# A change to a kernel

A Trainium2 kernel in Tile. Each change is traced through the code before it is run; then its result is given, and at the end why.

## The inputs

From the reference program:

~~~python
kernel_name = 'mk_gnn_resnorm_d4_gnn_r32_69cb88'
~~~

The reference program's inputs, by name, type and shape:

~~~text
x: float32 [3125, 128]
src: int32 [103125]
dst: int32 [103125]
edge_weight: float32 [103125]
L0_gnn_weight: float32 [128, 128]
L0_gnn_b: float32 [128]
L1_gnn_W: float32 [128, 128]
L1_gnn_att_src: float32 [4, 32]
L1_gnn_att_dst: float32 [4, 32]
L1_gnn_gat_bias: float32 [128]
L1_gnn_skip_W: float32 [128, 128]
L1_gnn_skip_b: float32 [128]
L1_gnn_ln_g: float32 [128]
L1_gnn_ln_b: float32 [128]
L2_gnn_Wq: float32 [128, 128]
L2_gnn_Wk: float32 [128, 128]
L2_gnn_Wv: float32 [128, 128]
L2_gnn_Wo: float32 [128, 128]
L3_gnn_w1_l: float32 [128, 256]
L3_gnn_w1_r: float32 [128, 256]
L3_gnn_b1: float32 [256]
L3_gnn_w2_l: float32 [256, 128]
L3_gnn_w2_r: float32 [256, 128]
L3_gnn_b2: float32 [128]
~~~

## The kernel

This version passes the check below. Parts that the changes do not touch are left out, as marked.

~~~python
from contextlib import ExitStack
import concourse.bass as bass
from concourse import mybir
from concourse.masks import make_identity
from concourse._compat import with_exitstack
F32 = mybir.dt.float32
BF16 = mybir.dt.bfloat16
F16 = mybir.dt.float16
F32R = mybir.dt.float32r
I32 = mybir.dt.int32
AF = mybir.ActivationFunctionType
OP = mybir.AluOpType
AX = mybir.AxisListType
PSUM = bass.MemoryType.PSUM
P = 128
N = 3125
NB = 25
NP = NB * P
NF = N // P
NR = N - NF * P
E = 103125
# ... lines 22 to 28 left out
H, C = 4, 32
# ... lines 30 to 34 left out
):
    nc = tc.nc
    cst = ctx.enter_context(tc.tile_pool(name="cst", bufs=1))
# ... lines 38 to 41 left out
    ident = cst.tile([P, P], F32, name="ident")
# ... lines 43 to 55 left out
    def after_all(d, those):
        for e in those:
            info = mybir.DependencyInfo(mybir.DependencyClass.Sync, mybir.DependencyReason.DATA)
            tc.add_manual_dep(d.ins, e.ins.name, info, reason="additions to the table")
    with ExitStack() as st:
        ep = st.enter_context(tc.tile_pool(name="ep", bufs=1))
# ... lines 62 to 70 left out
        rest = E - full
# ... lines 72 to 102 left out
        g_row = row("g_row", l1_g, P)
        b_row = row("b_row", l1_b, P)
# ... lines 105 to 159 left out
    def copy(o, i):
        evac[0] ^= 1
        if evac[0]:
            nc.scalar.copy(o, i)
        else:
            nc.vector.tensor_copy(o, i)
    def transposed(ps, o, i):
        for b0, n in GB:
# ... lines 168 to 172 left out
        for b0, n in GB:
# ... lines 174 to 181 left out
        for b0, n in GB:
# ... lines 183 to 191 left out
    def layer_norm(o, i):
        with tc.tile_pool(name="ln", bufs=1) as lp:
            bs = lp.tile([P, NB, 6], F32, name="bs")
            mv = lp.tile([P, NB, 2], F32, name="mv")
# ... lines 196 to 199 left out
            sd = lp.tile([P, NB], F32, name="sd")
# ... lines 201 to 205 left out
    with ExitStack() as st:
        fp = st.enter_context(tc.tile_pool(name="fp0", bufs=1))
        cp = st.enter_context(tc.tile_pool(name="cp0", bufs=2))
        ps = st.enter_context(tc.tile_pool(name="ps0", bufs=1, space=PSUM))
        ap = st.enter_context(tc.tile_pool(name="ap0", bufs=1, space=PSUM))
        xT = fp.tile([P, NP], F32, name="xT")
# ... lines 212 to 228 left out
    with ExitStack() as st:
        lp = st.enter_context(tc.tile_pool(name="lp1", bufs=1))
        asr = lp.tile([P, H, NP], F32, name="asr")
        adc = lp.tile([P, NB, H], F32, name="adc")
        with tc.tile_pool(name="fp1", bufs=1) as fp, tc.tile_pool(name="ps1", bufs=4, space=PSUM) as ps:
            xT = fp.tile([P, NP], F32, name="xT")
# ... lines 235 to 250 left out
        cp = st.enter_context(tc.tile_pool(name="cp1", bufs=2))
        sp = st.enter_context(tc.tile_pool(name="sp1", bufs=3))
        ps = st.enter_context(tc.tile_pool(name="ps1b", bufs=4, space=PSUM))
# ... lines 254 to 320 left out
    with ExitStack() as st:
        lp = st.enter_context(tc.tile_pool(name="lp2", bufs=1))
        qT = lp.tile([P, NP], F32, name="qT")
        kT = lp.tile([P, NP], F32, name="kT")
        with tc.tile_pool(name="fp2", bufs=1) as fp, tc.tile_pool(name="ps2", bufs=4, space=PSUM) as ps:
            xT = fp.tile([P, NP], F32, name="xT")
# ... lines 327 to 332 left out
        cp = st.enter_context(tc.tile_pool(name="cp2", bufs=2))
        sp = st.enter_context(tc.tile_pool(name="sp2", bufs=3))
        ps = st.enter_context(tc.tile_pool(name="ps2b", bufs=3, space=PSUM))
        ss = st.enter_context(tc.tile_pool(name="ss2", bufs=3, space=PSUM))
        ap = st.enter_context(tc.tile_pool(name="ap2", bufs=2, space=PSUM))
        for i in range(NB):
# ... lines 339 to 357 left out
            nc.vector.reciprocal(z, z)
            acc = ap.tile([P, 512], F32, name="acc")
            ct = cp.tile([P, NB, P], F32, name="ct")
            for b0, n in GB:
                tr = ps.tile([P, 512], F32, name="tr")
                for k in range(n):
                    nc.tensor.transpose(tr[:, k * P : (k + 1) * P], cc[:, (b0 + k) * P : (b0 + k + 1) * P], ident)
                copy(ct[:, b0 : b0 + n, :].rearrange("p b d -> p (b d)"), tr[:, : n * P])
            nc.sync.dma_start(ctd[:, :, i * P : (i + 1) * P].rearrange("b p d -> p b d"), ct)
            for b0, n in GB:
                tr = ps.tile([P, 512], F32, name="tr")
                for k in range(n):
                    nc.tensor.transpose(tr[:, k * P : (k + 1) * P], t[:, (b0 + k) * P : (b0 + k + 1) * P], ident)
                eT = sp.tile([P, 512], F32, name="eT")
# ... lines 372 to 378 left out
    with ExitStack() as st:
        fp = st.enter_context(tc.tile_pool(name="fp3", bufs=1))
        cp = st.enter_context(tc.tile_pool(name="cp3", bufs=3))
        ps = st.enter_context(tc.tile_pool(name="ps3", bufs=1, space=PSUM))
        ap = st.enter_context(tc.tile_pool(name="ap3", bufs=1, space=PSUM))
        rdeg = fp.tile([P, NB], F32, name="rdeg")
        nc.vector.tensor_scalar(rdeg, deg, 1.0, None, OP.max)
        nc.vector.reciprocal(rdeg, rdeg)
        rdr = fp.tile([P, NP], F32, name="rdr")
        for b0, n in GB:
            t = ps.tile([P, 512], F32, name="tr")
            for k in range(n):
                nc.tensor.transpose(t[:, k * P : (k + 1) * P], rdeg[:, b0 + k : b0 + k + 1].to_broadcast([P, P]), ident)
            copy(rdr[:, b0 * P : (b0 + n) * P], t[:, : n * P])
        def mean(o, i):
            acc = ap.tile([P, len(CH), 512], F32, name="acc")
            for b in range(NB):
                ct = cp.tile([P, NP], F32, name="ct")
                nc.sync.dma_start(ct, ctd[b])
                for k, (c, n) in enumerate(CH):
                    nc.tensor.matmul(acc[:, k, :n], i[:, b, :], ct[:, c : c + n], start=(b == 0), stop=(b == NB - 1))
            for k, (c, n) in enumerate(CH):
                nc.vector.tensor_tensor(o[:, c : c + n], acc[:, k, :n], rdr[:, c : c + n], OP.mult)
        xT = fp.tile([P, NP], F32, name="xT")
        transposed(ps, xT, x)
        aT = fp.tile([P, NP], F32, name="aT")
        mean(aT, x)
        uT = fp.tile([P, 2, NP], F32, name="uT")
        for f in range(2):
            for c, n in CH:
                t = ps.tile([P, 512], F32, name="tr")
                nc.tensor.matmul(t[:, :n], w1l[:, f * P : (f + 1) * P], aT[:, c : c + n], start=True, stop=False)
                nc.tensor.matmul(t[:, :n], w1r[:, f * P : (f + 1) * P], xT[:, c : c + n], start=False, stop=True)
                nc.scalar.activation(uT[:, f, c : c + n], t[:, :n], AF.Relu, bias=b1[:, f : f + 1])
        for b0, n in GB:
# ... lines 414 to 421 left out
        vT = fp.tile([P, NP], F32, name="vT")
# ... lines 423 to 434 left out
ER = 816
# ... lines 436 to 453 left out
QG = [(0, 12), (12, 13)]
GN = 13
LN = N - (NB - 1) * P
GT = [(0, 4), (4, 4), (8, 4), (12, 4), (16, 4), (20, 2), (22, 2), (24, 1)]
NE = N + 1
CN = [(c, min(512, NE - c)) for c in range(0, NE, 512)]
# ... lines 460 to 465 left out
):
    nc = tc.nc
    cst = ctx.enter_context(tc.tile_pool(name="f_cst", bufs=1))
# ... lines 469 to 472 left out
    ident = cst.tile([P, P], F32, name="f_ident")
    make_identity(nc, ident)
    ident_b = cst.tile([P, P], BF16, name="ident_b")
    nc.vector.tensor_copy(ident_b, ident)
    ones = cst.tile([P, P], F32, name="ones")
    nc.vector.memset(ones, 1.0)
# ... lines 479 to 484 left out
    def copy(o, i):
        rr[0] ^= 1
        if rr[0]:
            nc.scalar.copy(o, i)
        else:
            nc.vector.tensor_copy(o, i)
    def load(name, ap, shape):
        t = cst.tile(shape, F32, name=name)
        with tc.issue_after(x_load.ins):
# ... lines 494 to 499 left out
    def split3(pool, o, i, shape, name, room=None):
        nc.scalar.copy(o(0), i)
        t = pool.tile(room or shape, F32, name=name + "1")[:, 0 : shape[1]]
        nc.vector.tensor_tensor(t, i, o(0), OP.subtract)
        nc.scalar.copy(o(1), t)
        nc.vector.tensor_tensor(t, t, o(1), OP.subtract)
# ... lines 506 to 508 left out
    zero = ctx.enter_context(ExitStack())
    zps = zero.enter_context(tc.tile_pool(name="f_zps", bufs=1, space=PSUM))
    front = ctx.enter_context(ExitStack())
    kp = front.enter_context(tc.tile_pool(name="kp", bufs=2))
    op_ = front.enter_context(tc.tile_pool(name="f_oh", bufs=2))
    of_ = front.enter_context(tc.tile_pool(name="f_of", bufs=4))
    ep = front.enter_context(tc.tile_pool(name="f_ep", bufs=1))
    three = ctx.enter_context(ExitStack())
# ... lines 517 to 521 left out
    with ExitStack() as st:
# ... lines 523 to 527 left out
        rest = E - full * ER
        for t, v, pad, eng in ((dst_i, dst, 8000, nc.sync), (src_i, src, 0, nc.scalar), (w_f, ew, 0, nc.sync)):
# ... lines 530 to 533 left out
            eng.dma_start(t[full : full + 1, 0:rest], v[full * ER : E].rearrange("(p k) -> p k", p=1))
# ... lines 535 to 548 left out
        nc.vector.tensor_copy(diff[:, 0:1], ident[:, 0:1])
        nc.vector.tensor_tensor(diff[:, 1:], ident[:, 1:], ident[:, 0 : P - 1], OP.subtract)
# ... lines 551 to 577 left out
        nc.vector.tensor_tensor(less, wr[:, :, 0:RR], thr[:, :, None].to_broadcast([P, NG, RR]), OP.is_lt)
        cnt = ea.tile([P, NG], F32, name="cnt")
        nc.vector.tensor_reduce(cnt, less, AX.X, OP.add)
        nc.vector.tensor_tensor(cnt, cnt, wr[:, :, RR], OP.add)
        nc.vector.tensor_scalar(cnt, cnt, 1.0, 0.0, OP.subtract, OP.max)
# ... lines 583 to 585 left out
    for g in range(NG):
# ... lines 587 to 591 left out
        egs.append(eg)
    nc.gpsimd.memset(x[:, NF, :], 0.0)
    with tc.issue_after(td_store.ins):
        x_load = nc.sync.dma_start(x[:, 0:NF, :], x_in[0 : NF * P, :].rearrange("(b p) d -> p b d", p=P))
    nc.sync.dma_start(x[0:NR, NF, :], x_in[NF * P : N, :])
    def columns_of(g):
        eg = egs[g]
        kic = ep.tile([P, EW], F32, name="kic")
        nc.vector.tensor_scalar(
            kic.rearrange("p (a k) -> p a k", k=16), eg[:, :, 0, :], thr[:, g : g + 1], None, OP.subtract
# ... lines 602 to 608 left out
    def keys_of(kid, kic, wei):
# ... lines 610 to 615 left out
        for h in range(2):
            nc.tensor.transpose(t[:, h, :], kid[:, h * P : (h + 1) * P], ident)
            nc.tensor.transpose(t[:, 2 + h, :], kic[:, h * P : (h + 1) * P], ident)
        nc.scalar.copy(k_, t)
        t = cps.tile([P, 4, P], F32, name="t", tag="cw")
        for h in range(2):
            nc.tensor.transpose(t[:, h, :], wei[:, h * P : (h + 1) * P], ident)
        nc.scalar.activation(w_, t[:, 0:2, :], AF.Copy, scale=WS)
        def each(i, h):
            return i[:, h, :].rearrange("p (b w) -> p b w", w=BW)
        def pairs(i, h):
            return each(i, h)[:, :, :, None].to_broadcast([P, P // BW, BW, 2])
# ... lines 628 to 632 left out
        for h in range(2):
            nc.vector.tensor_tensor(each(wt, h), each(w_, h), w2[0][:, :, h, :, 0], OP.subtract)
# ... lines 635 to 637 left out
    def in_two(w_):
# ... lines 639 to 641 left out
        nc.gpsimd.tensor_scalar(u, u, WS, None, OP.subtract)
        nc.gpsimd.tensor_tensor(u, u, w_, OP.subtract)
# ... lines 644 to 657 left out
    g_row = row("f_g_row", l1_g, P)
    b_row = row("f_b_row", l1_b, P)
    att = cst.tile([P, 2 * H], F32, name="f_att")
    nc.gpsimd.memset(att, 0.0)
    for s, a in enumerate((l1_as, l1_ad)):
        for h in range(H):
            with tc.issue_after(x_load.ins):
# ... lines 665 to 680 left out
    for i in range(NL * WN, NP, 10):
        with tc.issue_after(x_load.ins):
            nc.sync.dma_start(wd[i : i + 10, :].rearrange("i k -> (i k)").rearrange("(p k) -> p k", p=P), none)
    def products_of_weights():
        nc.gpsimd.tensor_tensor(both, gb_row, sb_row, OP.add)
        tw = {}
        for name, w in (("l1", l1_wt), ("q", wqt), ("k", wkt), ("v", wvt)):
            t = zps.tile([P, P], F32, name="trw", tag="acc3")
            nc.tensor.transpose(t, w, ident)
# ... lines 690 to 700 left out
    def xw_of(b0, n):
        t = zps.tile([P, 512], F32, name="trx", tag="acc0")
        for k in range(n):
            nc.tensor.transpose(t[:, k * P : (k + 1) * P], x[:, b0 + k, :], ident)
        xT = ep.tile([P, 512], F32, name="f_xTb")
        nc.scalar.copy(xT[:, : n * P], t[:, : n * P])
        t = zps.tile([P, 512], F32, name="trx", tag="acc2")
        for k in range(n):
            nc.tensor.matmul(t[:, k * P : (k + 1) * P], xT[:, k * P : (k + 1) * P], l0_wt, start=True, stop=True)
# ... lines 710 to 712 left out
    def layer_norm(lp, o, i, blocks, scalar=False):
        b0, n = blocks
        bs = lp.tile([P, n, 6], F32, name="bs")
        mv = lp.tile([P, n, 2], F32, name="mv")
        for b in range(n):
            nc.vector.bn_stats(bs[:, b, :], i[:, b0 + b, :])
        for b in range(n):
            nc.vector.bn_aggr(mv[:, b, :], bs[:, b, :])
        sd = lp.tile([P, n], F32, name="sd")
        nc.vector.tensor_scalar(sd, mv[:, :, 1], EPS, None, OP.add)
        nc.scalar.activation(sd, sd, AF.Sqrt)
        nc.vector.reciprocal(sd, sd)
        if scalar:
            ms = lp.tile([P, n], F32, name="ms")
            nc.vector.scalar_tensor_tensor(ms, mv[:, :, 0], -1.0, sd, OP.mult, OP.mult)
            for b in range(n):
                nc.scalar.activation(
                    o[:, b0 + b, :], i[:, b0 + b, :], AF.Identity, bias=ms[:, b : b + 1], scale=sd[:, b : b + 1]
                )
            return
        for b in range(n):
            nc.vector.tensor_scalar(o[:, b0 + b, :], i[:, b0 + b, :], mv[:, b, 0:1], sd[:, b : b + 1], OP.subtract, OP.mult)
    def bias0(acc, n):
        for j in range(n):
            nc.tensor.matmul(acc[:, j, :], ones, l0_br, start=(j == 0), stop=False, skip_group_check=True)
    def adds0(pool, i, accs, blocks):
        b0, n = blocks
        steps = []
        for h in range(0, n, 10):
# ... lines 742 to 746 left out
            for j in range(h, h + m):
                steps.append(lambda j=j, a=cw[:, j - h, :]: nc.tensor.matmul(
# ... lines 749 to 751 left out
        return steps
# ... lines 753 to 762 left out
    sp = front.enter_context(tc.tile_pool(name="f_stg", bufs=2))
    SB = 2
    wv_ = wd.rearrange("(w i) (c d) -> w (i c) d", i=WN, d=P)
    def make(b):
# ... lines 767 to 773 left out
        def twos(k):
            k = k[:, b % 8, :, :, :].rearrange("p q w t -> p (q w) t")
            return k[:, :, None, :].to_broadcast([P, 2 * BW, P // 2, 2])
# ... lines 777 to 782 left out
        for o, k in ((ohd, kd2), (ohc, kc2)):
            for ww in some(0):
                nc.vector.tensor_tensor(
                    packed(o, ww), twos(k)[:, ww],
                    ramp.rearrange("p (a t) -> p a t", t=2)[:, None, :, :].to_broadcast(
# ... lines 788 to 792 left out
        for s in range(2):
# ... lines 794 to 796 left out
            wod.append(f)
# ... lines 798 to 810 left out
    with tc.issue_after(tip[0].ins), tc.issue_after(tip["keys"].ins):
# ... lines 812 to 814 left out
    for b in range(NBT):
# ... lines 816 to 818 left out
        if b % SB == 0:
            cs = sp.tile([P, NB, SB * BW * WN], BF16, name="cs")
            if b + SB == NBT:
                nc.gpsimd.memset(cs[:, :, ((SB - 1) * BW + LW) * WN :], 0.0)
        ws = sp.tile([P, BW, P], F32, name="ws")
        for k in range(0, nw, 4):
# ... lines 825 to 833 left out
            for j in range(4):
                for q in range(2):
                    w = q * BW + k + j
                    for s in range(2):
                        made = nc.tensor.matmul(
# ... lines 839 to 857 left out
        if b == NBT - 1:
            for i in range(0, ZA, 2):
                two = of_.tile([P, 2 * 8, P], F32, name="wod")
                for j in range(2):
                    nc.sync.dma_start(
                        two[:, j * 8 : j * 8 + NB - Z0, :].rearrange("p c d -> p (c d)"),
                        wd[(i + j) * P : (i + j + 1) * P, Z0 * P : NB * P],
                    )
                    extra.append((i + j, two[:, j * 8 : j * 8 + NB - Z0, :]))
# ... lines 867 to 874 left out
        if b == 2:
            with tc.issue_after(made.ins):
# ... lines 877 to 880 left out
            order = ExitStack()
# ... lines 882 to 890 left out
    for a, (b0, n) in zip(acc1, left):
# ... lines 892 to 900 left out
    i0 = (NBT - SB) * BW * WN
# ... lines 902 to 906 left out
    def turned(ps, xT, b0, n, tag="tr"):
        t = ps.tile([P, 512], F32, name="tr", tag=tag)
        for k in range(n):
            nc.tensor.transpose(t[:, k * P : (k + 1) * P], x[:, b0 + k, :], ident)
        copy(xT[:, b0 * P : (b0 + n) * P], t[:, : n * P])
    lp = ctx.enter_context(tc.tile_pool(name="f_p12", bufs=1))
    xT = lp.tile([P, NP], F32, name="f_xT")
    self_ = lp.tile([P, NB, H, C + 1], F32, name="self_")
    vo = self_.rearrange("p b h c -> p b (h c)")
    nq = lp.tile([P, NB], F32, name="nq")
# ... lines 917 to 922 stand in the diff
        due.append((now[0] + k, f))
    def step():
        todo = [f for k, f in due if k <= now[0]]
        due[:] = [(k, f) for k, f in due if k > now[0]]
        for f in todo:
            f()
        now[0] += 1
    def bank():
        return spare[-1]()
    def highest(sp, v, n):
        t = bank()
        nc.tensor.transpose(t[0:n, 0:P], v, ident)
        m = sp.tile([P, 1], F32, name="m_all")
        nc.vector.memset(m, 0.0)
        nc.vector.tensor_reduce(m[0:n, :], t[0:n, 0:P], AX.X, OP.max)
        d = sp.tile([P, 2 * H], F32, name="d_all")[:, 0:n]
        nc.vector.tensor_scalar(d, ident[:, 0:n], m[:, 0:1], None, OP.mult)
        return d
    def spread(d, n, o):
# ... lines 942 to 948 stand in the diff
            nc.vector.bn_stats(bs[:, b, :], i[:, i0 + b, :])
        for b in range(n):
# ... lines 951 to 961 stand in the diff
            nc.scalar.activation(
                o[:, i0 + b, :], i[:, i0 + b, :], AF.Identity, bias=ms[:, b : b + 1], scale=sd[:, b : b + 1]
            )
    def turn4(junk, b0, n):
        def one():
# ... lines 967 to 973 stand in the diff
            for k in range(m):
                b = b0 + k0 + k
                nc.tensor.matmul(t[:, 2 * k * P : 2 * (k + 1) * P], xT[:, b * P : (b + 1) * P], wyv, start=True, stop=True)
            def out_():
                for k in range(m):
                    b = b0 + k0 + k
                    nc.scalar.activation(
                        junk.tile([P, P], BF16, name="junk2"), t[:, 2 * k * P : (2 * k + 1) * P], AF.Square,
                        accum_out=nq[:, b : b + 1],
                    )
                nc.vector.tensor_copy(
# ... lines 985 to 1035 stand in the diff
        sa = l1.tile([P, NB, 2 * H], F32, name="sa")
        nas = l1.tile([P, NB, H], F32, name="nas")
        bas = l1.tile([P, NB, H], F32, name="bas")
        fa = l1.tile([P, 2, NB, H], F32, name="fa")
        fb = l1.tile([P, 2, NB, H], F32, name="fb")
        own1 = l1.tile([P, NB, H], F32, name="own1")
        km = l1.tile([P, H], F32, name="km")
        add_ = dram.tile([H, NP], F32, name="add_")
        nc.gpsimd.memset(vp[:, :, :, 0, V1 - 1 : V1], 1.0)
# ... lines 1045 to 1048 left out
        fp = st.enter_context(tc.tile_pool(name="f_fp1", bufs=2))
        cp = st.enter_context(tc.tile_pool(name="f_cp1", bufs=6))
        mp = st.enter_context(tc.tile_pool(name="f_mp1", bufs=6))
        dp = st.enter_context(tc.tile_pool(name="f_dp1", bufs=2))
        tail = ExitStack()
# ... lines 1054 to 1056 left out
        def scores1(g):
            b0, n = GB[g]
            tag = f"acc{min(g, 2) if b0 < Z0 else 1}"
            turned(zps, xT, b0, n, tag)
            t, a = (t8, b0) if b0 < Z0 else (zps.tile([P, 512], F32, name="tr_s", tag="acc0"), 0)
            for k in range(n):
                nc.tensor.matmul(
                    t[:, (a + k) * 2 * H : (a + k + 1) * 2 * H], xT[:, (b0 + k) * P : (b0 + k + 1) * P], watt,
# ... lines 1065 to 1069 left out
            nc.tensor.matmul(t[0:H, : n * P], watt[:, H:], xT[:, b0 * P : (b0 + n) * P], start=True, stop=True)
            ad = fp.tile([H, 512], F32, name="ad", bufs=1)
# ... lines 1072 to 1078 left out
        def factors(b0, n):
            b = slice(b0, b0 + n)
            kb = km[:, None, :].to_broadcast([P, n, H])
            ta = fp.tile([P, NB, H], F32, name="ta", bufs=1)[:, 0:n]
            nc.vector.tensor_tensor(ta, sa[:, b, 0:H], kb, OP.subtract)
            u = fp.tile([P, NB, H], F32, name="u", bufs=1)[:, 0:n]
            nc.vector.tensor_tensor(u, sa[:, b, H:], kb, OP.add)
            e = fp.tile([P, 2, NB, H], F32, name="e", bufs=1)[:, :, 0:n]
# ... lines 1087 to 1096 left out
        def values(b):
            n = min(2, NB - b)
            t = zps.tile([P, 2, P], F32, name="trw2", tag=f"acc{b // 2 % 2}")
            for k in range(n):
                nc.tensor.matmul(t[:, k, :], xT[:, (b + k) * P : (b + k + 1) * P], l1_wt, start=True, stop=True)
            h_ = t[:, 0:n].rearrange("p b (h c) -> p b h c", c=C)
            v = fp.tile([P, 2, H, 2 * F1], F32, name="v")[:, 0:n]
            for s in range(2):
                nc.vector.tensor_tensor(
                    v[:, :, :, s * F1 : s * F1 + C], h_, fa[:, s, b : b + n, :, None].to_broadcast([P, n, H, C]), OP.mult
                )
                nc.gpsimd.tensor_copy(v[:, :, :, s * F1 + C], fa[:, s, b : b + n])
            nc.gpsimd.tensor_tensor(
                self_[:, b : b + n, :, 0:C], v[:, :, :, 0:C], own1[:, b : b + n, :, None].to_broadcast([P, n, H, C]),
                OP.mult,
            )
            split3(fp, lambda s: vp[:, b : b + n, :, s, 0 : 2 * F1], v, [P, n, H, 2 * F1], "vs", [P, 2, H, 2 * F1])
            for k in range(n):
                nc.vector.tensor_scalar(
                    vp[:, b + k, :, :, 2 * F1 : 3 * F1], vp[:, b + k, :, :, F1 : 2 * F1], -1.0, None, OP.mult
                )
# ... lines 1118 to 1123 stand in the diff
                adr = dp.tile([P, GN * P], F32, name="adr")
                nc.sync.dma_start(
                    adr[:, : n * P],
                    bass.AP(tensor=add_.tensor, offset=add_.offset + h * NP + i0 * P, ap=[[0, P], [1, n * P]]),
                )
                adrs[g, h] = adr
            ct = cp.tile([P, GN * P], BF16, name="ct1")
# ... lines 1131 to 1144 stand in the diff
        keep = {}
        def top():
            heads(t8, 0, Z0)
            ex = fp.tile([P, H], F32, name="ex", bufs=1)
            nc.vector.tensor_reduce(ex, sa[:, 0:Z0, 0:H].rearrange("p b h -> p h b"), AX.X, OP.max)
            keep["d"] = highest(fp, ex, H)
        marks[7] = top
        marks[9] = lambda: (spread(keep["d"], H, km), factors(0, Z0))
        ready = 0
        for i in range(NB):
# ... lines 1155 to 1158 left out
            if i in (19, 21, 23):
                masks(*items[(i - 19) // 2])
            if i >= 13 and i % 2:
                values(ready)
                ready += 2
        tail.close()
        sp = st.enter_context(tc.tile_pool(name="f_sp1", bufs=2))
        later(3, lambda: scores1(Z0 // 4))
        later(5, lambda: scores1(Z0 // 4 + 1))
        later(7, lambda: factors(Z0, NB - Z0))
        for g, (b0, n) in enumerate(left):
            end0(acc1[g], b0, n)
        def in_range():
# ... lines 1172 to 1188 stand in the diff
                return acc[k // 2][:, k % 2 * HW : (k % 2 + 1) * HW].rearrange("p (s c) -> p s c", s=3)[:, :, a:z]
            nc.tensor.matmul(
# ... lines 1191 to 1197 stand in the diff
        def skips(b, last):
            n = min(4, last - b)
            t = bank()
            for k in range(n):
# ... lines 1202 to 1213 stand in the diff
            pool = lp if last else sp
            nz = pool.tile([P, GN, PW], F32, name="nz")[:, 0:n]
            for k in range(0, n, 2):
                m = min(2, n - k)
                nc.vector.tensor_reduce(
                    nz[:, k : k + m], acc[k // 2][:, 0 : m * HW].rearrange("p (b s c) -> p b c s", s=3, c=PW), AX.X, OP.add
                )
            hi = nz[:, :, 0:F1]
            lo = nz[:, :, F1 : 2 * F1]
            fbb = [fb[:, s, i0 : i0 + n, h, None].to_broadcast([P, n, F1]) for s in range(2)]
# ... lines 1224 to 1226 left out
            nc.gpsimd.tensor_tensor(hi, hi, self_[:, i0 : i0 + n, h, :], OP.add)
            if h == 0:
                nc.gpsimd.tensor_copy(deg[:, i0 : i0 + n], nz[:, :, 2 * F1])
            def quotients():
                rz = pool.tile([P, GN], F32, name="rz")[:, 0:n]
                nc.vector.tensor_scalar(rz, hi[:, :, C], 1e-38, None, OP.max)
                nc.vector.reciprocal(rz, rz)
                nc.gpsimd.tensor_tensor(
                    hi[:, :, 0:C], hi[:, :, 0:C], rz[:, :, None].to_broadcast([P, n, C]), OP.mult
# ... lines 1236 to 1252 stand in the diff
            if (g, h, c) == (1, 0, 0):
                zero.close()
                ap = st.enter_context(tc.tile_pool(name="f_ap1", bufs=1, space=PSUM))
                spare.append(lambda: ap.tile([P, 512], F32, name="few"))
            if c == 0:
                if g == 0:
                    acc = [zps.tile([P, 512], F32, name="acc1", tag=f"acc{k}") for k in (3, 4, 2)]
# ... lines 1260 to 1290 stand in the diff
    cb3 = ctx.enter_context(tc.tile_pool(name="f_cb3", bufs=4))
    ips = {}
    def in_parts(g, i):
        n = GB[g][1]
        o = p3.tile([P, n, 2, P], F32R, name=f"ip{g}")
        nc.scalar.copy(o[:, :, 0, :], i)
        nc.vector.tensor_tensor(o[:, :, 1, :], i, o[:, :, 0, :], OP.subtract)
        return o
    turns3 = [0]
    early = {}
    def loaded(i):
        t = cb3.tile([P, CW], BF16, name="ct3", bufs=5)
        w = 1
        for d in i.shape[1:]:
            w *= d
        o = t[:, 0:w]
        if len(i.shape) == 3:
            o = o.rearrange("p (b n) -> p b n", b=i.shape[1])
        nc.sync.dma_start(o, i)
        return t, w
    def widened(t, w, on_v=2):
        o = cb3.tile([P, CW], F32R, name="cr3")
        turns3[0] += 1
        if turns3[0] % on_v == 0:
# ... lines 1315 to 1321 left out
    with ExitStack() as st:
        l2 = st.enter_context(tc.tile_pool(name="f_lp2", bufs=1))
        yT = l2.tile([P, NP], F32, name="yT")
        cp = st.enter_context(tc.tile_pool(name="f_cp2", bufs=3))
        ss = st.enter_context(tc.tile_pool(name="f_ss2", bufs=3, space=PSUM))
        ap = st.enter_context(tc.tile_pool(name="f_ap2", bufs=1, space=PSUM))
        spare.append(lambda: ss.tile([P, 512], F32, name="s"))
        ends.append(l2)
        def turned_y(a, n):
            t = bank()
            nc.tensor.matmul(t[:, :n], wyv[:, 0:P], xT[:, a : a + n], start=True, stop=True)
            copy(yT[:, a : a + n], t[:, :n])
        def degrees():
            nc.vector.tensor_scalar(rdeg, deg, 1.0, None, OP.max)
            nc.vector.reciprocal(rdeg, rdeg)
            rd_ = dram.tile([NB, P], F32, name="rd_")
            t = bank()
            nc.tensor.transpose(t[0:NB, 0:P], rdeg, ident)
# ... lines 1340 to 1343 left out
        items = [(q, c) for q in range(len(QG)) for c in range(NB)]
        es = {}
        split = QG[1][0] * P
        def scores(q, c):
            i0, n = QG[q]
            w = min(n * P, N - i0 * P)
            ct = cp.tile([P, 13 * P], BF16, name="ct2")
            nc.sync.dma_start(ct[:, :w], ctd[c, :, i0 * P : i0 * P + w])
# ... lines 1352 to 1354 left out
            for a, m in SN[q]:
                s = ss.tile([P, 512], F32, name="s")
                nc.tensor.matmul(
                    s[:, :m], xT[:, c * P : (c + 1) * P], yT[:, i0 * P + a : i0 * P + a + m], start=True, stop=True
                )
                nc.scalar.activation(e[:, a : a + m], s[:, :m], AF.Exp, bias=nm[:, q : q + 1], scale=scale)
                nc.vector.tensor_tensor(e[:, a : a + m], e[:, a : a + m], ct[:, a : a + m], OP.mult)
            es[q, c] = e
        def products2(acc, q, c, k):
            nc.tensor.matmul(
                acc[k // 3][:, (k % 3) * (P + 1) : (k % 3 + 1) * (P + 1)], es[q, c][:, k * P : (k + 1) * P],
                vo[:, c, 0 : P + 1], start=(c == 0 and k % 3 == 0),
                stop=(c == NB - 1 and (k % 3 == 2 or k == QG[q][1] - 1)), skip_group_check=True,
            )
        def finish2(q):
            i0, n = QG[q]
            halves = [(i0, n // 2), (i0 + n // 2, n - n // 2)]
            keep = {}
            def one(h):
                keep[h] = norm1(ends[-1], r, *halves[h])
                later(1, lambda: two(h))
            def two(h):
                norm2(keep[h], x, r, *halves[h])
                if h == 0:
                    later(1, lambda: one(1))
                elif q == 0:
                    for g in range(3):
                        later(1 + g, lambda g=g: ips.update({g: in_parts(g, x[:, 4 * g : 4 * g + 4, :])}))
            if q == 0:
                later(1, lambda: one(0))
# ... lines 1385 to 1388 left out
        scores(*items[0])
        acc = None
        for x_, (q, c) in enumerate(items):
# ... lines 1392 to 1394 left out
            step()
# ... lines 1396 to 1407 left out
            if x_ + 1 < len(items):
                scores(*items[x_ + 1])
# ... lines 1410 to 1412 left out
            elif c == NB - 1:
# ... lines 1414 to 1418 left out
                for k0 in range(0, n, 3):
# ... lines 1420 to 1423 left out
                    nc.vector.reciprocal(z[:, 0:m], z[:, 0:m])
# ... lines 1425 to 1432 left out
    HB = 3
    HC = 3
    with ExitStack() as st:
        fp = st.enter_context(tc.tile_pool(name="f_fp3", bufs=1))
        lp = st.enter_context(tc.tile_pool(name="f_lp3", bufs=2))
        ps = st.enter_context(tc.tile_pool(name="f_ps3", bufs=1, space=PSUM))
        ap = st.enter_context(tc.tile_pool(name="f_ap3", bufs=1, space=PSUM))
        aT = fp.tile([P, NP], F32, name="f_aT")
        uT = fp.tile([P, 2, NP], F32, name="f_uT")
# ... lines 1442 to 1446 left out
        def add1(ct, b, k):
            for s in range(2):
                done = nc.tensor.matmul(
                    acc[k][:, : CN[k][1]], ips[b // 4][:, b % 4, s, :], ct, start=(b == 0 and s == 0),
# ... lines 1451 to 1453 left out
        for b in range(NB - HB):
            for h in range(2):
                ct = early[b, h] if b < 2 else widened(*loaded(half3(b, h)))
                for k in ((0, 1, 2), (3, 4, 5, 6))[h]:
                    a = CN[k][0] - h * CN[3][0]
                    done = add1(ct[:, a : a + CN[k][1]], b, k)
            if 3 <= b < 17 and b % 2:
                with tc.issue_after(done.ins):
                    turned(ps, xT, *GB[(b - 3) // 2])
            if b == 18:
                sd = fp.tile([P, 2], F32, name="f_sumdeg")
                nc.vector.tensor_reduce(sd[:, 0:1], deg, AX.X, OP.add)
                nc.vector.tensor_reduce(sd[:, 1:2], whole.rearrange("p h k -> p (h k)"), AX.X, OP.add)
                t = ps.tile([P, 512], F32, name="tr")
                nc.tensor.matmul(t[:, 0:2], ones, sd, start=True, stop=True)
# ... lines 1469 to 1475 left out
        def hidden(k):
            c, n = CN[k]
            for f in range(2):
                t = ap.tile([P, 512], F32, name=f"acc3_{k}") if f == 0 else ps.tile([P, 512], F32, name="tr")
                nc.tensor.matmul(t[:, :n], w1l[:, f * P : (f + 1) * P], aT[:, c : c + n], start=True, stop=False)
                nc.tensor.matmul(t[:, :n], w1r[:, f * P : (f + 1) * P], xT[:, c : c + n], start=False, stop=True)
# ... lines 1482 to 1500 left out
        for k in range(K + 3):
            if k < K:
                c, n = CN[k]
                ct = widened(*loaded(ctd[NB - HB : NB, :, c : c + n].rearrange("b p n -> p b n")))
                for b in range(HB):
                    add1(ct[:, b * n : (b + 1) * n], NB - HB + b, k)
# ... lines 1507 to 1513 left out
        mv = fp.tile([P, NB, 2], F32, name="mv3")
        sg = {}
        by = {}
        def add2(acc, ct, b):
            for p in range(2):
                nc.tensor.matmul(
                    acc, ups[b // 4][:, b % 4, p, :], ct, start=(b == 0 and p == 0), stop=(b == NB - 1 and p == 1)
# ... lines 1521 to 1527 left out
        def turned_back(c, n):
# ... lines 1529 to 1531 left out
            for j in range(m):
                w = min(P, n - j * P)
                nc.tensor.transpose(t[0:w, j, :], sg[c][:, j * P : j * P + w], ident)
# ... lines 1535 to 1539 left out
        def moments(b, n):
# ... lines 1541 to 1543 left out
            ] + [lambda j=j: nc.vector.bn_aggr(mv[:, b + j, :], bs[:, j, :]) for j in range(n)]
        def some(name, n, d=F32):
            return lp.tile([P, 13], d, name=name)[:, 0:n]
        def root(b0, n, again):
            va = some("var3", n)
            sd = some("sd3", n)
            nc.vector.tensor_scalar(va, mv[:, b0 : b0 + n, 1], EPS, None, OP.add)
            nc.scalar.activation(sd, va, AF.Sqrt)
            if again:
                nc.scalar.activation(some("back3", 1), deg[:, 0:1], AF.Sigmoid)
            return b0, n, sd
        def factors3(b0, n, sd):
            ms = some("ms3", n)
            nc.vector.reciprocal(sd, sd)
            nc.vector.scalar_tensor_tensor(ms, mv[:, b0 : b0 + n, 0], -1.0, sd, OP.mult, OP.mult)
            for j in range(n):
                by[b0 + j] = sd[:, j : j + 1], ms[:, j : j + 1]
        def scaled(b0, n, on_v=False):
            for b in range(b0, b0 + n):
                sd, ms = by[b]
                if on_v:
                    nc.vector.tensor_scalar(x[:, b, :], r[:, b, :], sd, ms, OP.mult, OP.add)
                else:
                    nc.scalar.activation(x[:, b, :], r[:, b, :], AF.Identity, bias=ms, scale=sd)
# ... lines 1568 to 1597 left out
        after = iter(())
        first = [(bank3(k - 1, CN[k][1]), *CN[k]) for k in (1, 2, 3)]
        for b in range(NB):
            ct = widened(*loaded(ctd[b, :, CN[1][0] : CN[4][0]]))
            for acc, c, n in first:
                a = c - CN[1][0]
                add2(acc, ct[:, a : a + n], b)
        after = finish3(first)
        then = [(bank3(k - 1, CN[k][1]), *CN[k]) for k in (4, 5, 6)]
        for b in range(NB):
            ct = widened(*loaded(ctd[b, :, CN[4][0] : NE]), 3)
            for acc, c, n in then:
                a = c - CN[4][0]
                add2(acc, ct[:, a : a + n], b)
# ... lines 1612 to 1614 left out
        after = finish3(then)
        halves = [(bank3(6, 256), 0, 256), (bank3(0, 256), 256, 256)]
        held = []
        for b0 in (0, 3, 6, 9, 12, 13, 16, 19, 22):
            m = 1 if b0 == NB - HD - 1 else TW
            ct = widened(*loaded(ctd[b0 : b0 + m, :, 0:512].rearrange("b p n -> p b n")))
            if b0 >= NB - HD:
                held += [(b0 + j, ct[:, j * 512 : (j + 1) * 512]) for j in range(m)]
                continue
            for j in range(m):
                for acc, c, n in halves:
                    add2(acc, ct[:, j * 512 + c : j * 512 + c + n], b0 + j)
# ... lines 1627 to 1630 left out
        with tc.manual_schedule(engines={mybir.EngineType.DVE, mybir.EngineType.Activation}):
            one, two = halves
            for b, ct in held:
                add2(one[0], ct[:, 0:256], b)
            sigmoid(*one, nc.vector)
            for b, ct in held[: TW * 3]:
                add2(two[0], ct[:, 256:512], b)
            turned_back(0, 256)
            for b, ct in held[TW * 3 :]:
                add2(two[0], ct[:, 256:512], b)
            sigmoid(*two, nc.vector)
# ... lines 1642 to 1644 left out
            nc.scalar.activation(some("root3", 1), deg[:, 0:1], AF.Sqrt)
# ... lines 1646 to 1666 left out
def kernel(**inputs):
# ... lines 1668 to 1673 left out
    for name in _INS:
        a = _np.ascontiguousarray(inputs[name])
        arrays[f"in_{name}_dram"] = a
        args.append(nc.dram_tensor(f"in_{name}_dram", a.shape, mybir.dt.from_np(a.dtype), kind="ExternalInput").ap())
    for i, (shape, dtype) in enumerate(_OUTS):
        dt = mybir.dt.from_np(_np.dtype(dtype))
        args.append(nc.dram_tensor(f"out_{i}_dram", shape, dt, kind="ExternalOutput").ap())
# ... lines 1681 to 1684 left out
~~~

## The check

Each version is built for the chip and then run in the instruction-level simulator with its race detector on. The run must end, and the outputs must be finite and agree with the reference within bounds. A version can fail by a data race, a semaphore race, a deadlock, NaN or inf, wrong values, a read of memory that it has not written, or a refusal by the build. The simulator fills memory that was never written with NaN and refuses most reads of bytes that still belong to an earlier tile. Tile gives a tile its slot at its first write; tiles of one tag take their slots in the order in which the code first writes them, while other ready work may be reordered; a deadlock over slots is found when the kernel is built.

## Change 1, to the kernel above

~~~diff
--- before.py
+++ after.py
@@ -917,6 +917,7 @@
     nm = lp.tile([P, len(QG)], F32, name="f_nm")
     due = []
     now = [0]
+    lag = [1]
     spare = []
     ends = []
     def later(k, f):
@@ -942,7 +943,22 @@
         t = bank()
         nc.tensor.matmul(t[:, 0:n], ones, d, start=True, stop=True)
         nc.vector.tensor_copy(o, t[:, 0:n])
-    def norm1(sp, i, i0, n):
+    def most(sp, v, n, then):
+        t = bank()
+        nc.tensor.transpose(t[0:n, 0:P], v, ident)
+        def seen():
+            m = sp.tile([P, 1], F32, name="m_all")
+            nc.vector.memset(m, 0.0)
+            nc.vector.tensor_reduce(m[0:n, :], t[0:n, 0:P], AX.X, OP.max)
+            d = sp.tile([P, 2 * H], F32, name="d_all")[:, 0:n]
+            nc.vector.tensor_scalar(d, ident[:, 0:n], m[:, 0:1], None, OP.mult)
+            later(1, lambda: widely(d))
+        def widely(d):
+            t = bank()
+            nc.tensor.matmul(t[:, 0:n], ones, d, start=True, stop=True)
+            later(lag[0], lambda: then(t[:, 0:n]))
+        later(lag[0], seen)
+    def moments1(sp, i, i0, n):
         bs = sp.tile([P, 13, 6], F32, name="bs1")[:, 0:n]
         mv = sp.tile([P, 13, 2], F32, name="mv1")[:, 0:n]
         for b in range(n):
@@ -951,11 +967,20 @@
             nc.vector.bn_aggr(mv[:, b, :], bs[:, b, :])
         sd = sp.tile([P, 13], F32, name="sd1")[:, 0:n]
         nc.vector.tensor_scalar(sd, mv[:, :, 1], EPS, None, OP.add)
+        return mv, sd
+    def norm1(sp, i, i0, n):
+        mv, sd = moments1(sp, i, i0, n)
         nc.scalar.activation(sd, sd, AF.Sqrt)
         return sp, mv, sd
-    def norm2(state, o, i, i0, n):
+    def norm2(state, o, i, i0, n, on_v=False):
         sp, mv, sd = state
         nc.vector.reciprocal(sd, sd)
+        if on_v:
+            for b in range(n):
+                nc.vector.tensor_scalar(
+                    o[:, i0 + b, :], i[:, i0 + b, :], mv[:, b, 0:1], sd[:, b : b + 1], OP.subtract, OP.mult
+                )
+            return
         ms = sp.tile([P, 13], F32, name="ms1")[:, 0:n]
         nc.vector.scalar_tensor_tensor(ms, mv[:, :, 0], -1.0, sd, OP.mult, OP.mult)
         for b in range(n):
@@ -967,7 +992,7 @@
             t = bank()
             for k in range(n):
                 nc.tensor.transpose(t[:, k * P : (k + 1) * P], x[:, b0 + k, :], ident)
-            later(1, lambda: copy(xT[:, b0 * P : (b0 + n) * P], t[:, 0 : n * P]))
+            later(lag[0], lambda: copy(xT[:, b0 * P : (b0 + n) * P], t[:, 0 : n * P]))
         def two(k0):
             m = min(2, n - k0)
             t = bank()
@@ -985,51 +1010,59 @@
                     vo[:, b0 + k0 : b0 + k0 + m, 0:P],
                     t[:, 0 : 2 * m * P].rearrange("p (b t d) -> p b t d", t=2, d=P)[:, :, 1, :],
                 )
-            later(1, out_)
+            later(lag[0], out_)
         return one, two
     def bound2(sp, q):
         i0, n = QG[q]
         mq = sp.tile([P, 1], F32, name="mq")
         nc.vector.tensor_reduce(mq, nq[:, i0 : i0 + n], AX.X, OP.max)
-        d = highest(sp, mq, 1)
-        def rest():
+        def rest(t):
             mm = sp.tile([P, 1], F32, name="mm")
-            spread(d, 1, mm)
-            nc.scalar.activation(mm, mm, AF.Sqrt)
+            nc.scalar.activation(mm, t, AF.Sqrt)
             nc.vector.tensor_scalar(nm[:, q : q + 1], mm, -1.0001, None, OP.mult)
-        later(1, rest)
-    def finish1(sp, i0, n, gap, turns_at, bounds):
-        rs = r[:, i0 : i0 + n, :]
-        xs = x[:, i0 : i0 + n, :]
+        later(1, lambda: most(sp, mq, 1, rest))
+    def finish1(sp, i0, n, gap, on_v):
         keep = {}
         def first_norm():
-            keep["a"] = norm1(sp, r, i0, n)
-            later(gap[0], first_scale)
+            keep["a"] = moments1(sp, r, i0, n)
+            later(gap, first_root)
+        def first_root():
+            nc.scalar.activation(keep["a"][1], keep["a"][1], AF.Sqrt)
+            later(gap, first_scale)
         def first_scale():
-            norm2(keep["a"], r, r, i0, n)
-            nc.gpsimd.tensor_tensor(rs, rs, g_row[:, None, :].to_broadcast([P, n, P]), OP.mult)
-            nc.gpsimd.tensor_tensor(rs, rs, b_row[:, None, :].to_broadcast([P, n, P]), OP.add)
-            nc.gpsimd.tensor_tensor(rs, rs, xs, OP.add)
-            later(gap[1], second_norm)
+            mv, sd = keep["a"]
+            nc.vector.reciprocal(sd, sd)
+            for b in range(n):
+                i = r[:, i0 + b, :]
+                nc.vector.scalar_tensor_tensor(i, i, mv[:, b, 0:1], g_row, OP.subtract, OP.mult)
+                nc.vector.scalar_tensor_tensor(i, i, sd[:, b : b + 1], x[:, i0 + b, :], OP.mult, OP.add)
+            later(1, second_norm)
         def second_norm():
-            keep["b"] = norm1(sp, r, i0, n)
-            later(gap[0], second_scale)
-        def second_scale():
-            norm2(keep["b"], x, r, i0, n)
-            nc.gpsimd.memset(vo[:, i0 : i0 + n, P : P + 1], 1.0)
-            k = gap[2]
-            for b in range(0, n, 4):
-                m = min(4, n - b)
-                one, two = turn4(sp, i0 + b, m)
-                later(k, one)
-                later(k + turns_at[0], lambda two=two: two(0))
-                if m > 2:
-                    later(k + turns_at[1], lambda two=two: two(2))
-                k += turns_at[2]
-            later(k, lambda: nc.gpsimd.tensor_tensor(xs, xs, xs, OP.add))
-            for q in bounds:
-                later(k + 1, lambda q=q: bound2(sp, q))
+            keep["b"] = moments1(sp, r, i0, n)
+            later(gap, second_root)
+        def second_root():
+            sd = keep["b"][1]
+            nc.scalar.activation(sd, sd, AF.Sqrt)
+            later(gap, lambda: norm2((sp, *keep["b"]), x, r, i0, n, on_v))
         first_norm()
+    def turns1(sp, i0, n, each):
+        steps = []
+        for b in range(0, n, 4):
+            m = min(4, n - b)
+            one, two = turn4(sp, i0 + b, m)
+            steps.append(one)
+            steps.append(lambda two=two: two(0))
+            if m > 2:
+                steps.append(lambda two=two: two(2))
+        for k, f in enumerate(steps):
+            later(k * each, f)
+        return len(steps) * each
+    def doubled(i0, n):
+        nc.gpsimd.memset(vo[:, i0 : i0 + n, P : P + 1], 1.0)
+        for k in range(0, n, 3):
+            m = min(3, n - k)
+            xs = x[:, i0 + k : i0 + k + m, :]
+            later(k // 3, lambda xs=xs: nc.gpsimd.tensor_tensor(xs, xs, xs, OP.add))
     with ExitStack() as st:
         l1 = st.enter_context(tc.tile_pool(name="f_lp1", bufs=1))
         vp = l1.tile([P, NB, H, 3, V1], BF16, name="vp")
@@ -1118,6 +1151,7 @@
         items = [(g, h, c) for g in range(len(IG)) for h in range(H) for c in range(NB)]
         adrs = {}
         ready_ = {}
+        pins = {}
         def masks(g, h, c):
             i0, n = IG[g]
             if c == 0:
@@ -1131,14 +1165,14 @@
             nc.sync.dma_start(ct[:, : n * P], ctd[c, :, i0 * P : (i0 + n) * P])
             m = mp.tile([P, GN * P], BF16, name="cm")
             if c % 5 == 2:
-                nc.vector.scalar_tensor_tensor(
+                pins["v"] = nc.vector.scalar_tensor_tensor(
                     m[:, : n * P], adrs[g, h][:, : n * P], nas[:, c, h : h + 1], ct[:, : n * P], OP.is_gt, OP.mult
                 )
             else:
-                nc.scalar.activation(
+                pins["a"] = nc.scalar.activation(
                     m[:, : n * P], adrs[g, h][:, : n * P], AF.Relu, bias=bas[:, c, h : h + 1], scale=UP
                 )
-                nc.vector.tensor_tensor(m[:, : n * P], m[:, : n * P], ct[:, : n * P], OP.min)
+                pins["v"] = nc.vector.tensor_tensor(m[:, : n * P], m[:, : n * P], ct[:, : n * P], OP.min)
             ready_[g, h, c] = (ct, m)
         spare.append(lambda: zps.tile([P, 512], F32, name="few", tag="acc1"))
         marks = {3: lambda: scores1(0), 4: lambda: (scores1(1), scores1(2)), 5: lambda: scores1(3), 6: lambda: scores1(4)}
@@ -1172,17 +1206,16 @@
             ex = fp.tile([P, 2 * H], F32, name="ex2", bufs=1)
             nc.vector.tensor_reduce(ex[:, 0:H], sa[:, :, 0:H].rearrange("p b h -> p h b"), AX.X, OP.max)
             nc.vector.tensor_reduce(ex[:, H:], nas.rearrange("p b h -> p h b"), AX.X, OP.max)
-            d = highest(fp, ex, 2 * H)
-            def rest():
+            def rest(t):
                 ka = fp.tile([P, 2 * H], F32, name="ka", bufs=1)
-                spread(d, 2 * H, ka)
+                nc.vector.tensor_copy(ka, t)
                 nc.vector.tensor_tensor(ka[:, 0:H], ka[:, 0:H], km, OP.subtract)
                 nc.vector.tensor_scalar(ka[:, 0:H], ka[:, 0:H], 2.0, None, OP.mult)
                 nc.vector.tensor_tensor(ka[:, H:], ka[:, H:], km, OP.add)
                 sm = fp.tile([P, 1], F32, name="sm", bufs=1)
                 nc.vector.tensor_reduce(sm, ka, AX.X, OP.max)
                 nc.vector.tensor_scalar(good[:, 0:1], sm, GA, None, OP.is_le)
-            later(1, rest)
+            later(1, lambda: most(fp, ex, 2 * H, rest))
         def products(acc, g, h, c, k):
             ct, m = ready_[g, h, c]
             def out_(a, z):
@@ -1191,7 +1224,7 @@
                 out_(F1, PW), ct[:, k * P : (k + 1) * P], vp[:, c, h, :, 2 * F1 : V1],
                 start=(c == 0 and k % 2 == 0), stop=False, skip_group_check=True,
             )
-            nc.tensor.matmul(
+            pins["p"] = nc.tensor.matmul(
                 out_(0, 2 * F1), m[:, k * P : (k + 1) * P], vp[:, c, h, :, 0 : 2 * F1],
                 start=False, stop=(c == NB - 1 and (k % 2 == 1 or k == IG[g][1] - 1)), skip_group_check=True,
             )
@@ -1202,12 +1235,12 @@
                 nc.tensor.matmul(
                     t[:, k * P : (k + 1) * P], xT[:, (b + k) * P : (b + k + 1) * P], l1_swt, start=True, stop=True
                 )
-            later(1, lambda: nc.vector.tensor_tensor(
+            later(lag[0], lambda: nc.vector.tensor_tensor(
                 r[:, b : b + n, :], t[:, 0 : n * P].rearrange("p (b d) -> p b d", d=P),
                 both[:, None, :].to_broadcast([P, n, P]), OP.add,
             ))
             if b + n < last:
-                later(3, lambda: skips(b + n, last))
+                later(lag[0] + 1, lambda: skips(b + n, last))
         def sums(acc, g, h):
             i0, n = IG[g]
             last = (g, h) == (len(IG) - 1, H - 1)
@@ -1236,17 +1269,22 @@
                 )
                 rh = r[:, i0 : i0 + n, h * C : (h + 1) * C]
                 nc.gpsimd.tensor_tensor(rh, rh, hi[:, :, 0:C], OP.add)
-                if h < H - 1:
-                    return
-                if last:
-                    later(1, lambda: finish1(ends[-1], i0, n, (1, 3, 1), (2, 3, 3), (1,)))
-                    return
-                for b in range(0, n, 4):
-                    later(6 + 4 * b, lambda b=b: finish1(
-                        ends[-1], i0 + b, min(4, n - b), (2, 6, 3), (2, 4, 6), (0,) if b + 4 >= n else ()
-                    ))
-            later(1 if last else 6 if g or h else 16, quotients)
+                if h == H - 1:
+                    later(1, lambda: finish1(ends[-1], i0, n, 1, True))
+                    later(8, lambda: turns1(ends[-1], i0, n, 1))
+                    later(9, lambda: doubled(i0, n))
+                    later(20, lambda: bound2(ends[-1], 1))
+            def finished():
+                for k, b in enumerate(range(0, n, 4)):
+                    later(13 * k, lambda b=b: finish1(sp, i0 + b, min(4, n - b), 2, False))
+                    later(13 * k + 12, lambda b=b: turns1(sp, i0 + b, min(4, n - b), 5))
+                later(44, lambda: doubled(i0, n))
+                later(54, lambda: bound2(sp, 0))
+            later(1 if last else 9 if g or h else 18, quotients)
+            if (g, h) == (0, H - 1):
+                later(20, finished)
         ends.append(sp)
+        made = 3
         acc = None
         for x_, (g, h, c) in enumerate(items):
             i0, n = IG[g]
@@ -1260,31 +1298,44 @@
                     acc += [zpp.tile([P, 512], F32, name="acc1", tag=k) for k in ("tr_sa", "left0", "left1")]
                 else:
                     acc = [ap.tile([P, 512], F32, name=f"acc1_{k}") for k in range((n + 1) // 2)]
-            if (g, h, c) in ((0, 1, 2), (1, 0, 8)):
+            if (g, h, c) == (0, 1, 0):
+                lag[0] = 4
+            if (g, h, c) in ((0, 1, 0), (1, 0, 1)):
                 later(0, lambda: skips(i0, i0 + n))
             if (g, h, c) == (0, 2, 12):
                 later(0, in_range)
-            step()
+            if x_ % 5 == 4 and 2 <= x_ // 10 <= 9:
+                b = (x_ - 24) // 5 * 2
+                if b < NB:
+                    xs = x[:, b : min(b + 2, NB), :]
+                    nc.gpsimd.tensor_tensor(xs, xs, b_row[:, None, :].to_broadcast([P, xs.shape[1], P]), OP.add)
+            with ExitStack() as behind:
+                if x_ >= NB:
+                    for i in pins.values():
+                        behind.enter_context(tc.issue_after(i.ins))
+                step()
             if g == 0 and h == 0 and ready < NB and ready <= c + 4:
                 values(ready)
                 ready += 2
-            for y_ in range(max(3, x_ + 2), min(x_ + 3, len(items))):
-                masks(*items[y_])
+            while made < min(x_ + (3 if x_ < 20 else 4), len(items)):
+                masks(*items[made])
+                made += 1
             if x_ < 2:
                 for k in range(8):
                     products(acc, g, h, c, k)
                 for k in range(8, n):
                     for c_ in range(2 * c):
                         products(acc, g, h, c_, k)
-            elif c < NB - 2:
+            elif c < NB - 3:
                 for k in range(n):
                     products(acc, g, h, c, k)
             elif c == NB - 1:
                 for k in range(0, n, 2):
-                    for c_ in (NB - 2, NB - 1):
+                    for c_ in range(NB - 3, NB):
                         for k_ in range(k, min(k + 2, n)):
                             products(acc, g, h, c_, k_)
                 sums(acc, g, h)
+        lag[0] = 1
     p3 = ctx.enter_context(tc.tile_pool(name="f_p3", bufs=1))
     rdeg = p3.tile([P, NB], F32, name="f_rdeg")
     rdr = p3.tile([P, NP], F32, name="f_rdr")
~~~

### Trace

**Step 1. The hunks in order.**
- New `lag = [1]`, a delay in `step()` calls.
- New `most`: a transpose into `bank()`, `seen` after `lag[0]`, `widely` into another `bank()`, then the callback.
- `moments1` is split out of `norm1`; `norm2` gains `on_v`.
- `turn4`: both evacuations move from `later(1, ...)` to `later(lag[0], ...)`.
- `bound2` uses `most`; `finish1` is rewritten; `turns1` and `doubled` are new.
- `pins` collects the newest mask and product instructions.
- `in_range` uses `most`; `skips` uses `lag[0]`.
- `quotients` ends with `if h == H - 1:`; `finished` is new.
- Main loop: `lag[0] = 4` from (0,1,0), skips at (0,1,0) and (1,0,1), `b_row` added to `x`, `issue_after` around `step()`, masks up to three items ahead, products of the last three columns held until c = 24. `lag[0] = 1` after the loop.

**Step 2. Mask and count slots.** `cp` and `mp` have `bufs=6`. At c = 24 the live items are x_-2, x_-1, x_ (held columns 22, 23, 24) and x_+1 to x_+3 (made under `x_ + 4`). That is six. The tile of x_-3, column 21, had its products issued in its own iteration by `elif c < NB - 3`, so its slot is free for item x_+3. At x_=1 only item 3 is made. At x_=20 `made` goes from 22 to 24. Six slots suffice.

**Step 3. The clock of `later` and `step`.** `later` does `due.append((now[0] + k, f))`. `step` first fixes `todo`, keeping insertion order, then runs it, then does `now[0] += 1`. Let S(x) be the step of iteration x, with now = x. A `later(0, f)` called inside S(x) is absent from that `todo` and runs in S(x+1). A call after the step, as from `sums`, sees now = x+1.

**Step 4. Skips.** For g = 0 they start at S(25), are read at S(29), and repeat at 30 and 35 with reads at 34 and 39. Head 0's quotients come from `sums` at x_=24: 25+18 = S(43), after the last write of `r`. For g = 1, with 13 blocks by `QG`-like sizes (`GN = 13`), they start at 101, 106, 111, 116 and are read at 105, 110, 115, 120. Head 0's quotients run at 125+9 = S(134). These writes of `r` precede its additions.

**Step 5. Is a zps bank read after `zero.close()`?** That close is at x_=100. `in_range` enters at S(62): bank at 63, `seen` at 67, second bank at 68, callback at 72. The last group 0 skip is read at 39. Nothing deferred holds a zps tile at 100.

**Step 6. Bank supply for g = 1.** `ap` is opened with `bufs=1`, and `spare` gets `ap.tile([P, 512], F32, name="few")`. Each tile is 512 fp32, one 2 KiB bank. The `acc` of group 1 takes `(13 + 1) // 2 = 7` banks, so `few` is the eighth and last. As the Trainium skill's PSUM page puts it, there are eight banks per partition. Two live `few` tiles therefore cannot exist. The second must wait until every accessor of the first is done.

**Step 7. Who finishes group 0?** `sums` for (0,3) runs at x_=99, now = 100. `later(9, quotients)` gives S(109), and `later(20, finished)` gives S(120). Inside `quotients` the guard is `if h == H - 1:`, and it does not test the group. It holds for g = 0 with h = 3. At S(109) it queues `finish1(..., 0, 12, 1, True)` for 110, `turns1(..., 0, 12, 1)` for 117, `doubled` for 118 and `bound2(..., 1)` for 129. `finished` then queues the same blocks again. So group 0 is processed twice: normalized, added and normalized again over the changed `x` and `r`. Even if the build succeeded, values would be wrong. `bound2` at 129 would also reduce `nq[:, 12:25]`, which no printed line has written by then.

**Step 8. Does `turns1` at S(117) keep the copy ahead of its reader?** `each` is 1 and `lag[0]` is 4. The steps for blocks 0 to 3 get due values 117 (`one`), 118 (`two(0)`) and 119 (`two(2)`). S(118) runs both `one` and `two(0)`.
- `one`: t1 = `few`, four transposes of `x`, then `later(4, copy xT[:, 0:512])`, due 122.
- `two(0)`: t2 = `few`, and its first write is `matmul(t[...], xT[:, 0:P], wyv, ...)`.

In code order the matmul reads `xT[:, 0:256]` before the copy that writes `xT[:, 0:512]`. The copy therefore carries a write-after-read dependency on that matmul. The matmul writes t2, whose only slot is t1's. That slot is released only after t1's last accessor, which is the copy. The chain is: matmul waits for slot, slot waits for copy, copy waits for matmul. Reordering other ready work cannot open this cycle.

**Step 9. Would the `finished` path have the same shape?** It queues `turns1` at 120+12 = S(132) with `each` 5. `one` is due 132 and runs in S(133), so its copy is due 133+4 = 137. `two(0)` is due 132+5 = 137 and was inserted earlier, so in S(137) it runs first. Again it reads `xT` before the copy and needs the single `few` slot. The cycle exists independently of the guard in step 7.

**Step 10. Group 1 after the loop.** `lag[0]` is 1 and the bank becomes `ss` with three buffers. `quotients` runs at 201, `turns1` at 209, `one` and `two(0)` both at 210, and the copy at 211. `two(0)` reads stale `xT`, and `two(2)`, due 211, was queued before the copy too. That gives wrong `vo` and `nq`.

**Step 11. Remaining places.** `pins` adds same-engine edges only to earlier instructions, so it closes no cycle alone. `scalar_tensor_tensor` in `first_scale` has SBUF inputs and a [P,1] fp32 scalar, which is legal. `most` lets ScalarE and VectorE read PSUM, which the Trainium skill's PSUM page allows.

**Step 12. Weighing.** The slot cycle over `few` is certain on any schedule and is met while scheduling, before execution. The double finish, the unwritten `nq` and the stale `xT` would come only at run time. The forecast is a deadlock found by the build, first at the `turns1` of group 0.

Verdict before the run: it deadlocks (chance of passing: 3 in 100).

### Result

The version deadlocked.

~~~text
DeadlockException: Deadlock detected!
Tile few_10882 (needed by I-10883, InstMatmult from kernel.py::1001) is waiting for a slot of tag 'few' (without tag= or offset=, a tile's tag is its name) of pool 'f_ap1' (bufs=1); all of that tag's slots are held by few_10877.
Tile ct2_13920 (needed by I-13921, InstDMACopy from kernel.py::1402) is waiting for a slot of tag 'ct2' (without tag= or offset=, a tile's tag is its name) of pool 'f_cp2' (bufs=3); all of that tag's slots are held by ct2_13812, ct2_13831, ct2_13863.
Tile cr3_15788 (needed by I-15789, InstTensorCopy from kernel.py::1368) is waiting for a slot of tag 'cr3' (without tag= or offset=, a tile's tag is its name) of pool 'f_cb3' (bufs=4); all of that tag's slots are held by cr3_15459, cr3_15494, cr3_15529, cr3_15564.
Tile ct3_15846 (needed by I-15847, InstDMACopy from kernel.py::1360) is waiting for a slot of tag 'ct3' (without tag= or offset=, a tile's tag is its name) of pool 'f_cb3' (bufs=5); all of that tag's slots are held by ct3_15786, ct3_15796, ct3_15808, ct3_15818, ct3_15836.
If the tiles on a line above must be live at the same time, raise bufs= for their tag or give some of them another tag.
  line 1732, in kernel: with _tile.TileContext(nc) as tc:
~~~

## Trying a fix

Step 8 found it: `few_10882`, for the matmul at line 1001 (`two`), waits on `few_10877` of `one`; steps 7, 9, 10 hold. Needed: `if last`, each turn queued behind its evacuation, and in group 1 doubling after the transposes and `bound2` before S(224).

~~~diff
--- before.py
+++ after.py
@@ -1055,13 +1055,15 @@
             if m > 2:
                 steps.append(lambda two=two: two(2))
-        for k, f in enumerate(steps):
-            later(k * each, f)
-        return len(steps) * each
-    def doubled(i0, n):
+        def run(k):
+            steps[k]()
+            if k + 1 < len(steps):
+                later(each, lambda: run(k + 1))
+        run(0)
+    def doubled(i0, n, wait=0):
         nc.gpsimd.memset(vo[:, i0 : i0 + n, P : P + 1], 1.0)
         for k in range(0, n, 3):
             m = min(3, n - k)
             xs = x[:, i0 + k : i0 + k + m, :]
-            later(k // 3, lambda xs=xs: nc.gpsimd.tensor_tensor(xs, xs, xs, OP.add))
+            later(wait + k // 3, lambda xs=xs: nc.gpsimd.tensor_tensor(xs, xs, xs, OP.add))
     with ExitStack() as st:
         l1 = st.enter_context(tc.tile_pool(name="f_lp1", bufs=1))
@@ -1270,13 +1272,13 @@
                 rh = r[:, i0 : i0 + n, h * C : (h + 1) * C]
                 nc.gpsimd.tensor_tensor(rh, rh, hi[:, :, 0:C], OP.add)
-                if h == H - 1:
+                if last:
                     later(1, lambda: finish1(ends[-1], i0, n, 1, True))
-                    later(8, lambda: turns1(ends[-1], i0, n, 1))
-                    later(9, lambda: doubled(i0, n))
-                    later(20, lambda: bound2(ends[-1], 1))
+                    later(7, lambda: turns1(ends[-1], i0, n, 1))
+                    later(9, lambda: doubled(i0, n, 8))
+                    later(19, lambda: bound2(ends[-1], 1))
             def finished():
                 for k, b in enumerate(range(0, n, 4)):
                     later(13 * k, lambda b=b: finish1(sp, i0 + b, min(4, n - b), 2, False))
-                    later(13 * k + 12, lambda b=b: turns1(sp, i0 + b, min(4, n - b), 5))
+                    later(13 * k + 12, lambda b=b: turns1(sp, i0 + b, min(4, n - b), 4))
                 later(44, lambda: doubled(i0, n))
                 later(54, lambda: bound2(sp, 0))
~~~

Each turn now queues its evacuation before its successor, so with `each` equal to `lag[0]` the single `few` bank is read first. Group 0 turns start at 132, 145, 158 and drain by 144, 157, 170. Group 1 transposes at 208, 211, 214, 217; doubling starts at 218; `nm` is written at 224, just ahead of the scores of q = 1. That last margin is zero, and left-out lines of layer 2 could upset it; a pass is still likelier than not. Chance of passing: 77 in 100.

The patched version passed the check.

The run confirms that the build completes and the values agree; the patched version was not run on a chip. The patch cures the fault, giving up the spacing of 5. "`bound2` before S(224)" is loose: it already ran at S(221), and `nm` came at 225. The printed loop of layer 2 runs `step()` before `scores(*items[x_ + 1])`, which first reads `nm` of q = 1 right after S(224). That deadline, and so the need for the earlier `turns1` and `bound2`, assumes that the left-out lines of layer 2 neither call `step()` nor write `nm`. The doubling wait was not tested alone.

## Why change 1 failed

The rule that decides the case: a tile's slot comes free only after its last accessor, so an evacuation must be traced before the next tile of a one-slot tag whose first writer also reads the evacuation's destination. The message names the tile that holds the slot, and `bufs=1` is in the code.

Before the change the evacuation ran one step after `one`, and `two(0)` two steps after `one`.

Another fault stood behind it: in group 1 `doubled` started at S(211), while `one` still had to transpose blocks at S(212) and later. `x` must be transposed before it is doubled.

On a chip. The build stops while the instructions are being ordered, so no program exists and nothing reaches a chip.

The trace in hindsight. The forecast of a deadlock was right. Step 8 decided it: `few` has one slot, S(118) holds both `one` and `two(0)`, and the copy comes at 122. Steps 7, 9 and 10 hold on the printed lines, but their faults were never reached by the first run. The patched version has none of them, through `if last:` and the chained `run`. The trace did not notice that `doubled` overtakes the transposes of group 1, nor that `nm` of q = 1, written at S(225), comes after its first reader if the left-out lines of layer 2 neither call `step()` nor write `nm`. Step 4 takes block counts from `IG`, whose definition is left out. The patched version keeps step 2's lines and passes.

To carry over. When a change lengthens the deferral of a PSUM evacuation in a one-slot tag, or brings the next user of the tag closer, run the step counter by hand for each caller: the copy must be issued before the next user of that tag wherever it would otherwise have to wait for that user, as it does when that user reads the copy's destination. Count that a zero delay queued inside a step runs one step later.
